# A change to a kernel

A Trainium2 kernel in raw Bass. Each change is traced through the code before it is run; then its result is given, and at the end why.

## The inputs

From the reference program:

~~~python
kernel_name = 'mk_flamingo_gated_d2_seqx_r8_d25e2c'
~~~

The reference program's inputs, by name, type and shape:

~~~text
x: float32 [8, 128, 256]
ctx_2048: float32 [8, 128, 256]
g_xattn: float32 [2]
g_ffn: float32 [2]
L0_xattn_ssm_kernel: float32 [16, 256]
L0_xattn_D: float32 [16]
L0_ffn_w_gate: float32 [256, 64]
L0_ffn_w_shared_up: float32 [256, 128]
L0_ffn_w_shared_down: float32 [64, 256]
L0_ffn_w_up: float32 [64, 256, 64]
L0_ffn_w_down: float32 [64, 32, 256]
L1_xattn_time_decay: float32 [256]
L1_xattn_time_first: float32 [256]
L1_ffn_gate_weight: float32 [8, 256]
L1_ffn_w_gate: float32 [8, 176, 256]
L1_ffn_w_up: float32 [8, 176, 256]
L1_ffn_w_down: float32 [8, 256, 176]
L1_ffn_w_shared_gate: float32 [352, 256]
L1_ffn_w_shared_up: float32 [352, 256]
L1_ffn_w_shared_down: float32 [256, 352]
~~~

## The kernel

This version passes the check below. Parts that the changes do not touch are left out, as marked.

~~~python
from contextlib import ExitStack
import concourse.bass as bass
from concourse import mybir
F32 = mybir.dt.float32
F32R = mybir.dt.float32r
BF16 = mybir.dt.bfloat16
U32 = mybir.dt.uint32
I32 = mybir.dt.int32
ALU = mybir.AluOpType
ACT = mybir.ActivationFunctionType
AX = mybir.AxisListType
P = 128
B, R, C = 8, 128, 256
NT = C // P
# ... lines 15 to 20 left out
CF = 352
KT = (CF + P - 1) // P
CP = KT * P
E0, H0, TOP0, CAP0, HS0 = 64, 32, 6, 128, 64
ES0 = E0 + HS0 // H0
CH0 = ES0 * H0 // CF
CE0 = CF // H0
UW0 = CH0 * 2 * CF
NK0 = CH0 * KT
E1, H1, TOP1, HS1 = 8, 176, 2, 352
CH1 = (E1 * H1 + HS1) // CF
UW1 = CH1 * 2 * CF
NK1 = CH1 * KT
# ... lines 34 to 43 stand in the diff
Y0 = 4
S_D, S_GATE, S_TD, S_FS = 0, HEADS, HEADS + 4, HEADS + 4 + NT
S_WG0 = S_FS + NT
S_WG1 = S_WG0 + NT * E0
SMALL = S_WG1 + NT * E1
def build(nc, small_d, x, ctx_t, ctx_rev, conv_pad, w0, w1, out):
    es = ExitStack()
    with es:
        def sb(name, shape, dt=F32, stack=es):
            return stack.enter_context(nc.sbuf_tensor(name, shape, dt))
        def pb(name, shape):
            return es.enter_context(nc.psum_tensor(name, shape, F32))
        def sem(name):
            return es.enter_context(nc.semaphore(name))
# ... lines 58 to 62 left out
        wg0 = small[:, S_WG0:S_WG1].rearrange("p (t e) -> p t e", t=NT)
        wg1 = small[:, S_WG1:SMALL].rearrange("p (t e) -> p t e", t=NT)
# ... lines 65 to 71 stand in the diff
        iota0 = sb("iota0", [P, E0])
        nhalf = sb("nhalf", [P, B])
        gt = sb("gt", [P, 4])
# ... lines 75 to 79 left out
        c1 = sb("c1", [P, NT])
# ... lines 81 to 85 left out
        xn = sb("xn", [P, C])
# ... lines 87 to 98 left out
        cr = sb("cr", [P, NT, B, R], stack=a_stage)
        qn = oc[:].rearrange("p t b r -> p (t b r)").rearrange("p (b c) -> p b c", b=B)
        stage0 = sb("stage0", [P, SL, PC0], stack=a_stage)
        a_stage.close()
        w1u_hi = sb("w1u_hi", [P, NT * UW1], F32R)
        w1u_lo = sb("w1u_lo", [P, NT * UW1], F32R)
        ct = sb("ct", [P, NT, B, R])
# ... lines 106 to 113 stand in the diff
        sb_ = sb("sb_", [P, NT, R + 1])
# ... lines 115 to 121 stand in the diff
        sc = sb("sc", [P, E0])
        v8 = sb("v8", [P, 8])
        i8 = sb("i8", [P, 8], U32)
        f8 = sb("f8", [P, 8])
        mask = sb("mask", [P, E0])
        maskb = sb("maskb", [P, E0], BF16)
# ... lines 128 to 130 left out
        msc = sb("msc", [P, E0])
        g = sb("g", [P, 2, ES0])
        nmx = sb("nmx", [P, 1])
        bst2 = sb("bst2", [P, 6])
        mv2 = sb("mv2", [P, 2])
# ... lines 136 to 148 stand in the diff
        def up1(low, t, a, b):
# ... lines 150 to 158 stand in the diff
        stage0_in = [sem(f"stage0_in{i}") for i in range(SL)]
        stage1_in = [sem(f"stage1_in{i}") for i in range(SL)]
        memset_ok, const_ok, iota_ok = sem("memset_ok"), sem("const_ok"), sem("iota_ok")
        passed_dve = sem("passed_dve")
        setup_dve, setup_act = sem("setup_dve"), sem("setup_act")
        s0_hi, s0_lo = sem("s0_hi"), sem("s0_lo")
        s1_hi, s1_lo = sem("s1_hi"), sem("s1_lo")
        qstep, qvar_ok, qrstd_ok, qn_ok = sem("qstep"), sem("qvar_ok"), sem("qrstd_ok"), sem("qn_ok")
        qT_ps, qT_ok = sem("qT_ps"), sem("qT_ok")
        toep_ok, z_dve, z_pool = sem("toep_ok"), sem("z_dve"), sem("z_pool")
        conv_ps, oc_ok = sem("conv_ps"), sem("oc_ok")
        prod_ok = sem("prod_ok")
        oT_ps, x1_ok = sem("oT_ps"), sem("x1_ok")
        ln_step, var_ok, rstd_ok, xn_ok = sem("ln_step"), sem("var_ok"), sem("rstd_ok"), sem("xn_ok")
        xT_ps, xT_ok, xT_hi_ok, xT_lo_ok = sem("xT_ps"), sem("xT_ok"), sem("xT_hi_ok"), sem("xT_lo_ok")
        lg_ps, nmx_ok, exp_ok, route, mask_ok = sem("lg_ps"), sem("nmx_ok"), sem("exp_ok"), sem("route"), sem("mask_ok")
        pos_ps, g_ok, run_ok = sem("pos_ps"), sem("g_ok"), sem("run_ok")
        up_ps, sil_ok, av_ok, hw_ok = sem("up_ps"), sem("sil_ok"), sem("av_ok"), sem("hw_ok")
        hT_ps, hT_hi_ok, hT_lo_ok, down_ps = sem("hT_ps"), sem("hT_hi_ok"), sem("hT_lo_ok"), sem("down_ps")
        x2_ok, x4_ok, pad_ok, hpad_ok = sem("x2_ok"), sem("x4_ok"), sem("pad_ok"), sem("hpad_ok")
        ln2_step, var2_ok, rstd2_ok, xn2_ok = sem("ln2_step"), sem("var2_ok"), sem("rstd2_ok"), sem("xn2_ok")
        kT_ps, ek_ok, ev_ok, wk, pk = sem("kT_ps"), sem("ek_ok"), sem("ev_ok"), sem("wk"), sem("pk")
        y_ok, yT_ps, x3_ok = sem("y_ok"), sem("yT_ps"), sem("x3_ok")
        block = es.enter_context(nc.Block())
        def dyn(t, b):
            if isinstance(b, int):
# ... lines 185 to 191 left out
        def _(sp):
# ... lines 193 to 195 left out
            def pieces0(grp):
                for k in range(SL):
                    if grp > 0:
                        sp.wait_ge(s0_lo, SL * (grp - 1) + k + 1)
                    at = (grp * SL + k) * PC0
# ... lines 201 to 208 left out
            for hg in range(2, NHG):
                pieces0(hg - 1)
                sp.wait_ge(toep_in, 16 * (hg - 1))
                sp.wait_ge(conv_ps, BLK * (hg - 1))
                toeplitz(hg, toep_in)
# ... lines 214 to 232 stand in the diff
            sp.wait_ge(out_done, 16 * B)
        @block.gpsimd
        def _(pool):
# ... lines 236 to 271 left out
            for k in range(SL):
                low0(SL * (NHG - 1) + k, k)
            def rstd(n):
                pool.wait_ge(var_ok, n + 1)
                pool.tensor_tensor(rs[:], ve[:], nhalf[:, 0:1], ALU.pow).then_inc(rstd_ok, 1)
            def rstd2(b):
                pool.wait_ge(var2_ok, b + 1)
# ... lines 279 to 290 stand in the diff
                                   av[:].rearrange("p (e h) -> p e h", e=CE0), grp, ALU.mult)\
                    .then_inc(hw_ok, 1)
            def low_up1(m, k):
                pool.wait_ge(s1_hi, m + 1)
                at = bass.ds(m * PCU1, PCU1)
                pool.tensor_tensor(w1u_lo[:, at], stage1[:, k, 0:PCU1], w1u_hi[:, at].bitcast(F32),
                                   ALU.subtract).then_inc(s1_lo, 1)
            def own_terms(b):
# ... lines 299 to 356 stand in the diff
                    n = 2 * i + (k + 2 + B)
                    rstd(n)
                    xT_low(n, k)
        @block.scalar
        def _(act):
# ... lines 362 to 369 left out
            for b in range(B):
                act.wait_ge(qT_ps, b + 1)
                act.activation(qt[:, :, b, :], M[b % 4][:, 0:C].rearrange("p (t r) -> p t r", t=NT),
                               ACT.Copy).then_inc(qT_ok, 1)
            with act.Fori(0, NHG) as grp:
                for k in range(SL):
                    act.wait_ge(stage0_in[k], 16 * (grp + 1))
                    act.activation(w0_hi[:, bass.ds((grp * SL + k) * PC0, PC0)], stage0[:, k, :],
# ... lines 378 to 386 stand in the diff
            def exp1(b):
                act.wait_ge(nmx_ok, b + 1)
# ... lines 389 to 461 stand in the diff
                return pe.transpose(dst, src, ident[:])
            pe.wait_ge(const_ok, 5)
            def q_turn(b):
# ... lines 465 to 467 left out
                for t in range(NT):
                    mm = turn(M[b % 4][:, t * P:(t + 1) * P], qn[:, b, t * P:(t + 1) * P])
# ... lines 470 to 488 left out
            def o_turn(b):
                if b >= 4:
                    pe.wait_ge(x1_ok, b - 3)
                for t in range(NT):
                    mm = turn(M[b % 4][:, t * P:(t + 1) * P], oc[:, t, b, :])
                mm.then_inc(oT_ps, 1)
            for b in range(B):
                o_turn(b)
            def pre(n):
# ... lines 498 to 521 stand in the diff
                parts = [(xT_hi, t, low) for t in range(NT) for low in (0, 1)] + [(xT_lo, t, 0) for t in range(NT)]
                for i, (xp, t, low) in enumerate(parts):
                    for half in range(2):
                        a = (2 * c + half) * CF
                        mm = pe.matmul(U[upar][:, half, 0:CF], xp[:, xpar, t, :], w(low, t, a, a + CF),
                                       start=(i == 0), stop=(i == len(parts) - 1))
# ... lines 528 to 619 stand in the diff
                ins.then_inc(s, 1)
                dve.wait_ge(s, value)
# ... lines 622 to 687 left out
            def tile_of(b):
                return dyn(xs, b)
# ... lines 690 to 695 left out
            def normed(n, b):
                if not (isinstance(n, int) and n == 0):
                    dve.wait_ge(xT_ps, n)
                dve.wait_ge(rstd_ok, n + 1)
                dve.tensor_scalar(xn[:], tile_of(b), mv[:, 0:1], rs[:, 0:1], ALU.subtract, ALU.mult)\
                    .then_inc(xn_ok, 1)
# ... lines 702 to 731 left out
            def route0(b):
                at = RT0 * b
                dve.wait_ge(exp_ok, b + 1)
                after(dve.tensor_scalar(sc[:], es0[:], 1.0, None, ALU.add), route, at + 1)
                after(dve.reciprocal(sc[:], sc[:]), route, at + 2)
                best(TOP0, E0, at + 2)
            def chosen0(b):
                chosen(TOP0, E0, RT0 * b + 2)
                dve.tensor_copy(maskb[:], mask[:]).then_inc(mask_ok, 1)
            def scores0(b):
                at = RT0 * b + 7
                dve.tensor_tensor(msc[:], mask[:], sc[:], ALU.mult).then_inc(route, 1)
                dve.tensor_reduce(den[:], v8[:, 0:TOP0], AX.X, ALU.add).then_inc(route, 1)
                dve.wait_ge(route, at + 2)
                dve.reciprocal(rden[:], den[:]).then_inc(route, 1)
            def weights0(b, par):
                at = RT0 * b + 10
                dve.wait_ge(pos_ps, b + 1)
                if not (isinstance(b, int) and b == 0):
                    dve.wait_ge(hw_ok, CH0 * b - CH0 + 1)
                dve.wait_ge(route, at)
                after(dve.scalar_tensor_tensor(out=g[:, par, 0:E0], in0=PS, scalar=float(CAP0), in1=msc[:],
                                               op0=ALU.is_lt, op1=ALU.mult), route, at + 1)
                dve.tensor_scalar(g[:, par, 0:E0], g[:, par, 0:E0], rden[:, 0:1], None, ALU.mult).then_inc(g_ok, 1)
                dve.tensor_tensor(run[:], run[:], maskb[:], ALU.add).then_inc(run_ok, 1)
# ... lines 757 to 769 stand in the diff
                dve.wait_ge(route, at + 10)
                after(dve.reciprocal(rden[:], den[:]), route, at + 11)
                dve.tensor_scalar(g[:, par, 0:E1], msc[:, 0:E1], rden[:, 0:1], None, ALU.mult).then_inc(g_ok, 1)
            def act0(q, par):
                dve.wait_ge(sil_ok, q + 1)
                if not (isinstance(q, int) and q == 0):
                    dve.wait_ge(hw_ok, q)
                dve.tensor_tensor(av[:], sil[:], U[par][:, 1, 0:CF], ALU.mult).then_inc(av_ok, 1)
            def act1(q, c, par, gpar):
                dve.wait_ge(sil_ok, q + 1)
                dve.wait_ge(hT_ps, q - 1)
                if c < CH1 - 1:
                    for e in range(2):
                        a = e * H1
                        ins = dve.scalar_tensor_tensor(out=hw[:, par, a:a + H1], in0=sil[:, a:a + H1],
                                                       scalar=g[:, gpar, 2 * c + e:2 * c + e + 1],
                                                       in1=U[par][:, 1, a:a + H1], op0=ALU.mult, op1=ALU.mult)
# ... lines 787 to 795 stand in the diff
                                         in1=tile_of(b), op0=ALU.mult, op1=ALU.add).then_inc(done, 1)
            def stats2(b):
                dve.wait_ge(x2_ok, b + 1)
                dve.sem_inc(passed_dve, 1)
                after(dve.bn_stats(bst2[:], tile_of(b)), ln2_step, 2 * b + 1)
            def variance2(b):
                after(dve.bn_aggr(mv2[:], bst2[:]), ln2_step, 2 * b + 2)
                dve.tensor_scalar(ve2[:], mv2[:, 1:2], LN_EPS, None, ALU.add).then_inc(var2_ok, 1)
            def normed2(b):
                dve.wait_ge(rstd2_ok, b + 1)
                dve.tensor_scalar(xn2[:], tile_of(b), mv2[:, 0:1], rs2[:, 0:1], ALU.subtract, ALU.mult)\
                    .then_inc(xn2_ok, 1)
            def scan(b, dst, src, ready):
                dve.wait_ge(*ready)
                for t in range(NT):
                    dve.tensor_tensor_scan(dst[:, t, 1:R + 1], dc[:, t:t + 1].to_broadcast([P, R]),
                                           src[:, t, :], 0.0, ALU.mult, ALU.add).then_inc(wk, 1)
            def with_own(b, own, s, count):
                dve.wait_ge(pk, PK * b + count)
                for t in range(NT):
# ... lines 816 to 937 stand in the diff
           L1_ffn_gate_weight, L1_ffn_w_gate, L1_ffn_w_up, L1_ffn_w_down, L1_ffn_w_shared_gate,
           L1_ffn_w_shared_up, L1_ffn_w_shared_down):
# ... lines 940 to 959 left out
    up0, sh0 = np.asarray(L0_ffn_w_up), np.asarray(L0_ffn_w_shared_up)
# ... lines 961 to 967 left out
    down1 = np.concatenate([np.asarray(L1_ffn_w_down).transpose(0, 2, 1).reshape(-1, C),
                            np.asarray(L1_ffn_w_shared_down).T])
# ... lines 970 to 985 left out
~~~

## The check

Each version is built for the chip and then run in the instruction-level simulator with its race detector on. The run must end, and the outputs must be finite and agree with the reference within bounds. A version can fail by a data race, a semaphore race, a deadlock, NaN or inf, wrong values, a read of memory that it has not written, or a refusal by the build. The simulator fills memory that was never written with NaN and refuses most reads of bytes that still belong to an earlier tile. The race detector takes semaphore waits and drains, with what follows from them, as order. Queue order serves between TensorE's matmuls and transposes, except in the row-tile case below; on another engine it does not order a compute instruction's write after an earlier compute instruction's read, whatever the distance. It also counts as data races, when nothing orders them, two engines on one PSUM bank and 32-partition quadrant, reads included; two matmuls from different row tiles of one tiling mode into one bank and quadrant; and two Pool instructions in which different Q7 cores both read or both write the same 16 partitions, the cores being counted from each operand's start partition. A wait on an engine's compute instruction covers its earlier compute instructions. Most reads of SBUF or PSUM bytes last written under another tensor's name are refused, padding included.

## Change 1, to the kernel above

~~~diff
--- before.py
+++ after.py
@@ -34,10 +34,16 @@
 Q1 = CH0 * B
 SL = 4
 PC0 = (NT * UW0 + NK0 * C) // (NHG * SL)
-NU1 = 2 * B
-PCU1 = NT * UW1 // NU1
-ND1 = 2 * SL
-PCD1 = NK1 * C // ND1
+PCU1 = NT * UW1 // (SL * B)
+NU1 = SL * B
+PCD1 = C
+ND1 = NK1
+DPR = (UW0 // 2) // C
+DP0 = ND1 - 2 * KT
+LAG = 3
+Q_END = Q1 + CH1 * B
+PIECES0 = (1, 2, 4, 5)
+SPLITS0 = (0, 1, 3, 4)
 RT0, RT1 = 11, 11
 WK = 10
 PK = 4
@@ -65,7 +71,7 @@
         xs = sb("xs", [P, B, C])
         w0_hi = sb("w0_hi", [P, NT * UW0 + NK0 * C], F32R)
         w0_lo = sb("w0_lo", [P, NT * UW0 + NK0 * C], F32R)
-        stage1 = sb("stage1", [P, SL, max(PCU1, PCD1)])
+        stage1 = sb("stage1", [P, SL, PCD1])
         ident = sb("ident", [P, P])
         tri = sb("tri", [P, P], BF16)
         ones = sb("ones", [P, P], BF16)
@@ -106,8 +112,8 @@
         sil = sb("sil", [P, CF])
         av = sb("av", [P, CF])
         hw = sb("hw", [P, 2, CP])
-        hT_hi = sb("hT_hi", [P, CP], F32R)
-        hT_lo = sb("hT_lo", [P, CP], F32R)
+        hT_hi = sb("hT_hi", [P, 2, CP], F32R)
+        hT_lo = sb("hT_lo", [P, 2, CP], F32R)
         ek = sb("ek", [P, NT, R])
         ev = sb("ev", [P, NT, R])
         sa = sb("sa", [P, NT, R + 1])
@@ -115,7 +121,7 @@
         xn2 = sb("xn2", [P, C])
         yt = xn2[:, :].rearrange("p (t r) -> p t r", t=NT)
         eq = sb("eq", [P, TOP0, E0])
-        xT = sb("xT", [P, 2, NT, R])
+        xT = sb("xT", [P, NT, R])
         xT_hi = sb("xT_hi", [P, 2, NT, R], F32R)
         xT_lo = sb("xT_lo", [P, 2, NT, R], F32R)
         es0 = sb("es0", [P, E0])
@@ -136,13 +142,12 @@
         ve2 = sb("ve2", [P, 1])
         rs2 = sb("rs2", [P, 1])
         U = [pb(f"U{i}", [P, 2, 512]) for i in range(2)]
-        HT = pb("HT", [P, 512])
+        HT = [pb(f"HT{i}", [P, 512]) for i in range(2)]
         DN = pb("DN", [P, 512])
         M0 = pb("M0", [P, 512])
-        M1 = pb("M1", [P, 512])
         Y = [U[0][:, 0, :], U[0][:, 1, :], U[1][:, 0, :], U[1][:, 1, :]]
-        M = [M0, M1, HT, DN]
-        XT, LG, PS = M0[:, 0:C], M0[:, C:C + E0], M0[:, C + E0:C + 2 * E0]
+        M = [M0, HT[0], HT[1], DN]
+        TURN, LG, PS = M0[:, 0:C], M0[:, C:C + E0], M0[:, C + E0:C + 2 * E0]
         LG1 = M0[:, C:C + E1]
         def up0(low, t, a, b):
             return (w0_hi, w0_lo)[low][:, t * UW0 + a:t * UW0 + b]
@@ -150,9 +155,10 @@
             return (w1u_hi, w1u_lo)[low][:, t * UW1 + a:t * UW1 + b]
         def down0(low, k):
             return (w0_hi, w0_lo)[low][:, NT * UW0 + k * C:NT * UW0 + (k + 1) * C]
-        D1_AT = NK1 * C
+        def down1_at(k):
+            return (k // DPR) * UW0 + (k % DPR) * C
         def down1(low, k):
-            return w0_hi[:, low * D1_AT + k * C:low * D1_AT + (k + 1) * C]
+            return (w0_hi, w0_lo)[low][:, down1_at(k):down1_at(k) + C]
         ctx_in = [sem(f"ctx_in{i}") for i in range(NT)]
         x_in, small_in, ct_in, out_done = sem("x_in"), sem("small_in"), sem("ct_in"), sem("out_done")
         toep0_in, toep_in = sem("toep0_in"), sem("toep_in")
@@ -214,19 +220,18 @@
             pieces0(NHG - 1)
             sp.wait_ge(x1_ok, B)
             sp.wait_ge(s0_lo, NHG * SL)
-            def piece1(m, k, at, width):
+            def piece1(k, at, width):
                 sp.dma_start(stage1[:, k, 0:width], w1[:, bass.ds(at, width)]).then_inc(stage1_in[k], 16)
             for k in range(SL):
-                piece1(k, k, k * PCU1, PCU1)
+                piece1(k, k * PCU1, PCU1)
             sp.dma_start(ct[:], ctx_t).then_inc(ct_in, 16)
-            with sp.Fori(1, NU1 // SL) as i:
+            with sp.Fori(1, B) as i:
                 for k in range(SL):
                     sp.wait_ge(s1_lo, SL * i + (k + 1 - SL))
-                    piece1(k, k, (SL * i + k) * PCU1, PCU1)
-            with sp.Fori(NU1 // SL, (NU1 + ND1) // SL) as i:
-                for k in range(SL):
-                    sp.wait_ge(s1_lo, SL * i + (k + 1 - SL))
-                    piece1(k, k, (SL * i + k) * PCD1 + (NT * UW1 - NU1 * PCD1), PCD1)
+                    piece1(k, (SL * i + k) * PCU1, PCU1)
+            for m in range(ND1):
+                sp.wait_ge(s1_lo, NU1 + m + 1 - SL)
+                piece1(m % SL, NT * UW1 + m * PCD1, PCD1)
             with sp.Fori(0, B) as b:
                 sp.wait_ge(x4_ok, b + 1)
                 sp.dma_start(out[bass.ds(b, 1)].rearrange("b r c -> r (b c)"), dyn(xs, b)).then_inc(out_done, 16)
@@ -279,12 +284,11 @@
                 pool.tensor_tensor(rs2[:], ve2[:], nhalf[:, 0:1], ALU.pow).then_inc(rstd2_ok, 1)
             def xT_low(n, par):
                 pool.wait_ge(xT_hi_ok, n + 1)
-                pool.tensor_tensor(xT_lo[:, par], xT[:, par], xT_hi[:, par].bitcast(F32), ALU.subtract)\
+                pool.tensor_tensor(xT_lo[:, par], xT[:], xT_hi[:, par].bitcast(F32), ALU.subtract)\
                     .then_inc(xT_lo_ok, 1)
-            def weigh(b, c, par):
-                q = CH0 * b + c
+            def weigh(q, c, par):
                 pool.wait_ge(av_ok, q + 1)
-                if c >= 2 or not (isinstance(b, int) and b == 0):
+                if not (isinstance(q, int) and q < 2):
                     pool.wait_ge(hT_ps, q - 1)
                 grp = g[:, par, c * CE0:(c + 1) * CE0].unsqueeze(2).to_broadcast([P, CE0, H0])
                 pool.tensor_tensor(hw[:, c % 2, 0:CF].rearrange("p (e h) -> p e h", e=CE0),
@@ -299,58 +303,70 @@
                 pool.wait_ge(ct_in, 16)
                 pool.wait_ge(ek_ok, b + 1)
                 pool.tensor_tensor(ev[:], ek[:], ctx_of(b), ALU.mult).then_inc(ev_ok, 1)
-            def scaled_sums(b):
-                pool.wait_ge(wk, WK * b + 4)
-                for s in (sb_, sa):
-                    pool.tensor_tensor(s[:, :, 0:R], s[:, :, 0:R], c1[:].unsqueeze(2).to_broadcast([P, NT, R]),
-                                       ALU.mult).then_inc(pk, 1)
+            def scaled_sum(b, s, count):
+                pool.wait_ge(wk, WK * b + count)
+                pool.tensor_tensor(s[:, :, 0:R], s[:, :, 0:R], c1[:].unsqueeze(2).to_broadcast([P, NT, R]),
+                                   ALU.mult).then_inc(pk, 1)
             def divided(b):
                 pool.wait_ge(wk, WK * b + WK)
                 pool.tensor_tensor(yt, ev[:], ek[:], ALU.mult).then_inc(pk, 1)
                 pool.wait_ge(pk, PK * b + 3)
                 pool.sem_inc(pk, 1)
                 pool.tensor_copy(yt[:, :, 0:1], ctx_of(b)[:, :, 0:1]).then_inc(y_ok, 1)
-            def tile0(b, par, first):
-                pool.wait_ge(g_ok, b + 1)
-                weigh(b, 0, par)
-                rstd(b + 1)
-                weigh(b, 1, par)
-                if not first:
-                    rstd2(b - 1)
-                xT_low(b + 1, 1 - par)
-                weigh(b, 2, par)
-                low_up1(2 * b, 2 * par)
-                weigh(b, 3, par)
-                if not first:
-                    own_terms(b - 1)
-                weigh(b, 4, par)
-                if not first:
-                    scaled_sums(b - 1)
-                low_up1(2 * b + 1, 2 * par + 1)
-                weigh(b, 5, par)
-                if not first:
-                    divided(b - 1)
+            def low_down1(k):
+                pool.wait_ge(s1_hi, NU1 + k + 1)
+                at = down1_at(k)
+                pool.tensor_tensor(w0_lo[:, at:at + C], stage1[:, k % SL, :], w0_hi[:, at:at + C].bitcast(F32),
+                                   ALU.subtract).then_inc(s1_lo, 1)
+            def step0(b, par, first, last):
+                q = CH0 * b + LAG
+                downs = iter(range(DP0))
+                for k in range(CH0):
+                    c, tile_par = (k + LAG) % CH0, par if k < CH0 - LAG else 1 - par
+                    if k == 0:
+                        if not first:
+                            rstd2(b - 1)
+                        rstd(b + 1)
+                    if k == 1:
+                        xT_low(b + 1, 1 - par)
+                    if k == 3 and not first:
+                        scaled_sum(b - 1, sb_, 2)
+                    if k == 3 and not last:
+                        pool.wait_ge(g_ok, b + 2)
+                    if k == 5 and not first:
+                        divided(b - 1)
+                    if c >= LAG or not last:
+                        weigh(q + k, c, tile_par)
+                    if k == 2 and not first:
+                        own_terms(b - 1)
+                    if k == 3 and not first:
+                        scaled_sum(b - 1, sa, 4)
+                    if last:
+                        for m in range(2 if k < 3 else 1):
+                            low_down1(next(downs))
+                    elif k in PIECES0:
+                        j = PIECES0.index(k)
+                        low_up1(SL * b + (SL + j), j)
             rstd(0)
             xT_low(0, 0)
-            tile0(0, 0, True)
+            pool.wait_ge(g_ok, 1)
+            for c in range(LAG):
+                weigh(c, c, 0)
+            for j in range(SL):
+                low_up1(j, j)
+            step0(0, 0, True, False)
             with pool.Fori(0, (B - 2) // 2) as i:
                 for k in range(2):
-                    tile0(2 * i + (k + 1), 1 - k, False)
-            tile0(B - 1, 1, False)
-            def low_down1(k):
-                pool.wait_ge(s1_hi, NU1 + k + 1)
-                at = k * PCD1
-                pool.tensor_tensor(w0_hi[:, D1_AT + at:D1_AT + at + PCD1], stage1[:, k % SL, 0:PCD1],
-                                   w0_hi[:, at:at + PCD1].bitcast(F32), ALU.subtract).then_inc(s1_lo, 1)
-            for k in range(4):
+                    step0(2 * i + (k + 1), 1 - k, False, False)
+            step0(B - 1, 1, False, True)
+            rstd2(B - 1)
+            rstd(B + 1)
+            for k in range(DP0, ND1):
                 low_down1(k)
-            rstd(B + 1)
-            for k in range(4, ND1):
-                low_down1(k)
-            rstd2(B - 1)
             xT_low(B + 1, 1)
             own_terms(B - 1)
-            scaled_sums(B - 1)
+            scaled_sum(B - 1, sb_, 2)
+            scaled_sum(B - 1, sa, 4)
             divided(B - 1)
             with pool.Fori(0, (B - 2) // 2) as i:
                 for k in range(2):
@@ -378,9 +394,9 @@
                                    ACT.Copy).then_inc(s0_hi, 1)
             def turned(n, par):
                 act.wait_ge(xT_ps, n + 1)
-                act.activation(xT[:, par].rearrange("p t r -> p (t r)"), XT, ACT.Copy).then_inc(xT_ok, 1)
+                act.activation(xT[:].rearrange("p t r -> p (t r)"), TURN, ACT.Copy).then_inc(xT_ok, 1)
                 act.wait_ge(xT_ok, n + 1)
-                act.activation(xT_hi[:, par], xT[:, par], ACT.Copy).then_inc(xT_hi_ok, 1)
+                act.activation(xT_hi[:, par], xT[:], ACT.Copy).then_inc(xT_hi_ok, 1)
             def exp0(b):
                 act.wait_ge(lg_ps, b + 1)
                 act.activation(es0[:], LG, ACT.Exp, scale=-1.0).then_inc(exp_ok, 1)
@@ -389,73 +405,81 @@
                 act.activation(es0[:, 0:E1], LG1, ACT.Exp, bias=nmx[:, 0:1]).then_inc(exp_ok, 1)
             def ek_of(b):
                 act.wait_ge(kT_ps, b + 1)
-                act.activation(ek[:].rearrange("p t r -> p (t r)"), M1[:, 0:C], ACT.Exp).then_inc(ek_ok, 1)
+                act.activation(ek[:].rearrange("p t r -> p (t r)"), TURN, ACT.Exp).then_inc(ek_ok, 1)
             def silu(q, par, read):
                 act.wait_ge(up_ps, q + 1)
                 if not (isinstance(q, int) and q == 0):
                     act.wait_ge(read, q)
                 act.activation(sil[:], U[par][:, 0, 0:CF], ACT.Silu).then_inc(sil_ok, 1)
-            def high(q):
+            def high(q, par):
                 act.wait_ge(hT_ps, q + 1)
-                if not (isinstance(q, int) and q == 0):
-                    act.wait_ge(down_ps, q)
-                act.activation(hT_hi[:], HT[:, 0:CP], ACT.Copy).then_inc(hT_hi_ok, 1)
-            def split_piece(b, j, k, loads):
-                act.wait_ge(stage1_in[k], 16 * loads)
-                act.activation(w1u_hi[:, bass.ds((2 * b + j) * PCU1, PCU1)], stage1[:, k, 0:PCU1], ACT.Copy)\
+                if not (isinstance(q, int) and q < 2):
+                    act.wait_ge(down_ps, q - 1)
+                act.activation(hT_hi[:, par], HT[par][:, 0:CP], ACT.Copy).then_inc(hT_hi_ok, 1)
+            def split_up1(group, j):
+                act.wait_ge(stage1_in[j], 16 * (group + 1))
+                act.activation(w1u_hi[:, bass.ds((SL * group + j) * PCU1, PCU1)], stage1[:, j, 0:PCU1], ACT.Copy)\
                     .then_inc(s1_hi, 1)
-            def tile0(b, par, first, last, loads):
-                for c in range(CH0):
-                    q = CH0 * b + c
-                    silu(q, c % 2, av_ok)
-                    if not (first and c == 0):
-                        high(q - 1)
-                    if c == 0:
-                        split_piece(b, 0, 2 * par, loads)
-                    if c == 1:
+            def split_down1(k):
+                act.wait_ge(stage1_in[k % SL], 16 * (B + k // SL + 1))
+                act.activation(w0_hi[:, down1_at(k):down1_at(k) + C], stage1[:, k % SL, :], ACT.Copy)\
+                    .then_inc(s1_hi, 1)
+            def step0(b, par, first, last):
+                q = CH0 * b + LAG
+                downs = iter(range(DP0))
+                for k in range(CH0):
+                    silu(q + k, (k + LAG) % 2, hw_ok if last and k > CH0 - LAG else av_ok)
+                    high(q + (k - 2), (k + LAG) % 2)
+                    if k == 0:
                         turned(b + 1, 1 - par)
-                    if c == 2:
+                    if last:
+                        for m in range(2 if k < 3 else 1):
+                            split_down1(next(downs))
+                    elif k in SPLITS0:
+                        split_up1(b + 1, SPLITS0.index(k))
+                    if k == 1:
                         if last:
                             exp1(0)
                         else:
                             exp0(b + 1)
                         if not first:
                             ek_of(b - 1)
-                    if c == 4:
-                        split_piece(b, 1, 2 * par + 1, loads)
             turned(0, 0)
             exp0(0)
-            tile0(0, 0, True, False, 1)
+            for c in range(LAG):
+                silu(c, c % 2, av_ok)
+            high(0, 0)
+            for j in range(SL):
+                split_up1(0, j)
+            step0(0, 0, True, False)
             with act.Fori(0, (B - 2) // 2) as i:
                 for k in range(2):
-                    tile0(2 * i + (k + 1), 1 - k, False, False, i + (k + 1))
-            tile0(B - 1, 1, False, True, B // 2)
-            def split_down1(k):
-                act.wait_ge(stage1_in[k % SL], 16 * (NU1 // SL + k // SL + 1))
-                act.activation(w0_hi[:, k * PCD1:(k + 1) * PCD1], stage1[:, k % SL, 0:PCD1], ACT.Copy)\
-                    .then_inc(s1_hi, 1)
-            def tile1(b, par, first, last):
-                for c in range(CH1):
-                    q = CH1 * b + (Q1 + c)
-                    silu(q, (CH1 * par + c) % 2, av_ok if first and c == 0 else hw_ok)
-                    high(q - 1)
-                    if first and c < 2:
-                        for k in range(4 * c, 4 * c + 4):
-                            split_down1(k)
-                    if c == 1 and not last:
+                    step0(2 * i + (k + 1), 1 - k, False, False)
+            step0(B - 1, 1, False, True)
+            def step1(b, par, first, last):
+                q = CH1 * b + (Q1 + LAG)
+                for k in range(CH1 if not last else CH1 - LAG):
+                    upar = (CH1 * par + LAG + k) % 2
+                    silu(q + k, upar, hw_ok)
+                    high(q + (k - 2), upar)
+                    if k == 0 and not last:
                         turned(b + (B + 1), 1 - par)
-                    if c == 2:
+                    if first and k < 2:
+                        for m in range(DP0 + KT * k, DP0 + KT * (k + 1)):
+                            split_down1(m)
+                    if k == 1:
                         if not last:
                             exp1(b + 1)
                         if first:
                             ek_of(B - 1)
                 if last:
-                    high(q)
-            tile1(0, 0, True, False)
+                    high(Q_END - 2, (Q_END - 2) % 2)
+                    high(Q_END - 1, (Q_END - 1) % 2)
+            step1(0, 0, True, False)
             with act.Fori(0, (B - 2) // 2) as i:
                 for k in range(2):
-                    tile1(2 * i + (k + 1), 1 - k, False, False)
-            tile1(B - 1, 1, False, True)
+                    step1(2 * i + (k + 1), 1 - k, False, False)
+            step1(B - 1, 1, False, True)
         @block.tensor
         def _(pe):
             def turn(dst, src):
@@ -498,24 +522,24 @@
                 pe.wait_ge(xn_ok, n + 1)
                 if isinstance(n, int) and n == 0:
                     pe.wait_ge(x1_ok, B)
-                else:
-                    pe.wait_ge(g_ok, n)
                 for t in range(NT):
-                    mm = turn(XT[:, t * P:(t + 1) * P], xn[:, t * P:(t + 1) * P])
+                    mm = turn(TURN[:, t * P:(t + 1) * P], xn[:, t * P:(t + 1) * P])
                 mm.then_inc(xT_ps, 1)
-            def logits(n, par, w, dst):
+            def logits(n, w, dst):
                 pe.wait_ge(xT_ok, n + 1)
+                if not (isinstance(n, int) and n == 0):
+                    pe.wait_ge(exp_ok, n)
                 for t in range(NT):
-                    mm = pe.matmul(dst, xT[:, par, t, :], w[:, t, :], start=(t == 0), stop=(t == NT - 1))
+                    mm = pe.matmul(dst, xT[:, t, :], w[:, t, :], start=(t == 0), stop=(t == NT - 1))
                 mm.then_inc(lg_ps, 1)
             def places(b):
                 pe.wait_ge(mask_ok, b + 1)
                 pe.wait_ge(run_ok, b + 1)
                 pe.matmul(PS, tri[:], maskb[:], start=True, stop=False)
                 pe.matmul(PS, ones[:], run[:], start=False, stop=True).then_inc(pos_ps, 1)
-            def up(q, n, xpar, c, upar, w):
+            def up(q, n, xpar, c, upar, w, read):
                 if not (isinstance(q, int) and q < 2):
-                    pe.wait_ge(hw_ok, q - 1)
+                    pe.wait_ge(read, q - 1)
                 if c == 0:
                     pe.wait_ge(xT_hi_ok, n + 1)
                     pe.wait_ge(xT_lo_ok, n + 1)
@@ -528,92 +552,99 @@
                 mm.then_inc(up_ps, 1)
             def turn_h(q, par):
                 pe.wait_ge(hw_ok, q + 1)
-                if not (isinstance(q, int) and q == 0):
-                    pe.wait_ge(hT_lo_ok, q)
+                if not (isinstance(q, int) and q < 2):
+                    pe.wait_ge(hT_lo_ok, q - 1)
                 for k in range(KT):
-                    mm = turn(HT[:, k * P:(k + 1) * P], hw[:, par, k * P:(k + 1) * P])
+                    mm = turn(HT[par][:, k * P:(k + 1) * P], hw[:, par, k * P:(k + 1) * P])
                 mm.then_inc(hT_ps, 1)
-            def down(q, c, chunks, w, free):
+            def down(q, par, c, chunks, w, free=None):
                 pe.wait_ge(hT_lo_ok, q + 1)
                 if free:
                     pe.wait_ge(*free)
                 for k in range(KT):
                     for i, (h, low) in enumerate(((hT_hi, 0), (hT_hi, 1), (hT_lo, 0))):
-                        mm = pe.matmul(DN[:, 0:C], h[:, k * P:(k + 1) * P], w(low, c * KT + k),
+                        mm = pe.matmul(DN[:, 0:C], h[:, par, k * P:(k + 1) * P], w(low, c * KT + k),
                                        start=(c == 0 and k == 0 and i == 0),
                                        stop=(c == chunks - 1 and k == KT - 1 and i == 2))
                 mm.then_inc(down_ps, 1)
             def kT(b):
                 pe.wait_ge(xn2_ok, b + 1)
+                pe.wait_ge(xT_ok, b + 3)
                 for t in range(NT):
-                    mm = turn(M1[:, t * P:(t + 1) * P], xn2[:, t * P:(t + 1) * P])
+                    mm = turn(TURN[:, t * P:(t + 1) * P], xn2[:, t * P:(t + 1) * P])
                 mm.then_inc(kT_ps, 1)
             def yT(b):
                 pe.wait_ge(y_ok, b + 1)
                 for t in range(NT):
-                    mm = turn(M1[:, t * P:(t + 1) * P], yt[:, t, :])
+                    mm = turn(TURN[:, t * P:(t + 1) * P], yt[:, t, :])
                 mm.then_inc(yT_ps, 1)
-            def tile0(b, par, first, last):
-                for c in range(CH0):
-                    q = CH0 * b + c
-                    up(q, b, par, c, c % 2, up0)
-                    if first and c == 0:
-                        places(0)
-                    if c >= 2 or not first:
-                        at = (c - 2) % CH0
-                        down(q - 2, at, CH0, down0, (x2_ok, b) if at == 0 and not first else None)
-                    if c == 2 and not first:
-                        kT(b - 1)
-                    if c > 0 or not first:
-                        turn_h(q - 1, (c - 1) % 2)
-                    if c == 1:
+            def step0(b, par, first, last):
+                q = CH0 * b + LAG
+                for k in range(CH0):
+                    c = (k + LAG) % CH0
+                    if k < CH0 - LAG:
+                        up(q + k, b, par, c, c % 2, up0, av_ok)
+                    elif last:
+                        if c == 0:
+                            pe.wait_ge(s1_lo, NU1)
+                        up(q + k, b + 1, 1 - par, c, c % 2, up1, hw_ok if c >= 2 else av_ok)
+                    else:
+                        up(q + k, b + 1, 1 - par, c, c % 2, up0, av_ok)
+                    turn_h(q + (k - 2), c % 2)
+                    if k == 1:
+                        if not first:
+                            kT(b - 1)
+                        logits(b + 1, wg1 if last else wg0, LG1 if last else LG)
+                    down(q + (k - LAG), (c + 1) % 2, k, CH0, down0, (x2_ok, b) if k == 0 and not first else None)
+                    if k == 0:
                         pre(b + 1)
-                    if c == 2:
-                        logits(b + 1, 1 - par, wg1 if last else wg0, LG1 if last else LG)
-                    if c == CH0 - 1:
-                        if not last:
-                            places(b + 1)
-                        if not first:
-                            yT(b - 1)
+                    if k == CH0 - LAG and not last:
+                        places(b + 1)
+                if not first:
+                    yT(b - 1)
             pre(0)
-            logits(0, 0, wg0, LG)
+            logits(0, wg0, LG)
             pe.wait_ge(s0_lo, NHG * SL)
-            tile0(0, 0, True, False)
+            for c in range(LAG):
+                up(c, 0, 0, c, c % 2, up0, av_ok)
+                if c == 0:
+                    places(0)
+            turn_h(0, 0)
+            step0(0, 0, True, False)
             with pe.Fori(0, (B - 2) // 2) as i:
                 for k in range(2):
-                    tile0(2 * i + (k + 1), 1 - k, False, False)
-            tile0(B - 1, 1, False, True)
-            def tile1(b, par, first, last):
-                for c in range(CH1):
-                    q = CH1 * b + (Q1 + c)
-                    upar = (CH1 * par + c) % 2
-                    up(q, b + B, par, c, upar, up1)
-                    if c < 2 and first:
-                        down(q - 2, c + CH0 - 2, CH0, down0, None)
-                    else:
-                        if first and c == 2:
-                            pe.wait_ge(s1_lo, NU1 + ND1)
-                        at = (c - 2) % CH1
-                        down(q - 2, at, CH1, down1, None if at else (x2_ok, B) if first else (x4_ok, b))
-                    if first and c == 2:
-                        kT(B - 1)
-                    turn_h(q - 1, 1 - upar)
-                    if c == 1 and not last:
+                    step0(2 * i + (k + 1), 1 - k, False, False)
+            step0(B - 1, 1, False, True)
+            def step1(b, par, first, last):
+                q = CH1 * b + (Q1 + LAG)
+                for k in range(CH1 if not last else CH1 - LAG):
+                    c, own = (k + LAG) % CH1, k < CH1 - LAG
+                    upar = (CH1 * par + LAG + k) % 2
+                    up(q + k, b + (B if own else B + 1), par if own else 1 - par, c, upar, up1, hw_ok)
+                    turn_h(q + (k - 2), upar)
+                    if k == 1:
+                        if first:
+                            kT(B - 1)
+                        if not last:
+                            logits(b + (B + 1), wg1, LG1)
+                    if first:
+                        pe.wait_ge(s1_lo, NU1 + KT * (k + 1))
+                    down(q + (k - LAG), 1 - upar, k, CH1, down1,
+                         None if k else (x2_ok, B) if first else (x4_ok, b))
+                    if k == 0 and not last:
                         pre(b + (B + 1))
-                    if c == 2 and not last:
-                        logits(b + (B + 1), 1 - par, wg1, LG1)
-                    if first and c == CH1 - 1:
-                        yT(B - 1)
-                if last:
-                    down(q - 1, CH1 - 2, CH1, down1, None)
-                    turn_h(q, upar)
-                    down(q, CH1 - 1, CH1, down1, None)
-            pe.wait_ge(s1_lo, NU1)
-            tile1(0, 0, True, False)
+                if first:
+                    yT(B - 1)
+            step1(0, 0, True, False)
             with pe.Fori(0, (B - 2) // 2) as i:
                 for k in range(2):
-                    tile1(2 * i + (k + 1), 1 - k, False, False)
-            tile1(B - 1, 1, False, True)
+                    step1(2 * i + (k + 1), 1 - k, False, False)
+            step1(B - 1, 1, False, True)
+            for c in range(CH1 - LAG, CH1):
+                q = Q_END - CH1 + c
+                if c < CH1 - 1:
+                    turn_h(q + 1, (q + 1) % 2)
+                down(q, q % 2, c, CH1, down1)
         @block.vector
         def _(dve):
             def after(ins, s, value):
@@ -757,13 +788,15 @@
             def logit_max(b):
                 dve.wait_ge(lg_ps, b + (B + 1))
                 dve.tensor_reduce(nmx[:], LG1, AX.X, ALU.max, negate=True).then_inc(nmx_ok, 1)
-            def route1(b, par):
+            def route1(b):
                 at = RT1 * b + RT0 * B
                 dve.wait_ge(exp_ok, b + (B + 1))
                 after(dve.tensor_reduce(den[:], es0[:, 0:E1], AX.X, ALU.add), route, at + 1)
                 after(dve.reciprocal(rden[:], den[:]), route, at + 2)
                 after(dve.tensor_scalar(sc[:, 0:E1], es0[:, 0:E1], rden[:, 0:1], None, ALU.mult), route, at + 3)
                 best(TOP1, E1, at + 3)
+            def weights1(b, par):
+                at = RT1 * b + RT0 * B
                 chosen(TOP1, E1, at + 3)
                 dve.tensor_tensor(msc[:, 0:E1], mask[:, 0:E1], sc[:, 0:E1], ALU.mult).then_inc(route, 1)
                 dve.tensor_reduce(den[:], v8[:, 0:TOP1], AX.X, ALU.add).then_inc(route, 1)
@@ -787,9 +820,10 @@
                 else:
                     ins = dve.tensor_tensor(hw[:, par, 0:CF], sil[:], U[par][:, 1, 0:CF], ALU.mult)
                 ins.then_inc(hw_ok, 1)
-            def low(q):
+            def low(q, par):
                 dve.wait_ge(hT_hi_ok, q + 1)
-                dve.tensor_tensor(hT_lo[:], HT[:, 0:CP], hT_hi[:].bitcast(F32), ALU.subtract).then_inc(hT_lo_ok, 1)
+                dve.tensor_tensor(hT_lo[:, par], HT[par][:, 0:CP], hT_hi[:, par].bitcast(F32), ALU.subtract)\
+                    .then_inc(hT_lo_ok, 1)
             def add(q, b, gate, done):
                 dve.wait_ge(down_ps, q)
                 dve.scalar_tensor_tensor(out=tile_of(b), in0=DN[:, 0:C], scalar=gt[:, gate:gate + 1],
@@ -816,122 +850,134 @@
                     dve.scalar_tensor_tensor(out=own[:, t, :], in0=own[:, t, :], scalar=c2[:, t:t + 1],
                                              in1=s[:, t, 0:R], op0=ALU.mult, op1=ALU.add).then_inc(wk, 1)
             def inverse(b, t):
-                dve.wait_ge(wk, WK * b + 5 + t)
+                dve.wait_ge(wk, WK * b + 6)
                 dve.reciprocal(ek[:, t, :], ek[:, t, :]).then_inc(wk, 1)
             def add_y(b):
                 dve.wait_ge(yT_ps, b + 1)
-                dve.scalar_tensor_tensor(out=tile_of(b), in0=M1[:, 0:C], scalar=gt[:, 1:2],
+                dve.scalar_tensor_tensor(out=tile_of(b), in0=TURN, scalar=gt[:, 1:2],
                                          in1=tile_of(b), op0=ALU.mult, op1=ALU.add).then_inc(x3_ok, 1)
-            def tile0(b, par, first, last):
-                q = CH0 * b
+            def step0(b, par, first, last):
+                q = CH0 * b + LAG
+                def act_of(k):
+                    c = (k + LAG) % CH0
+                    if last and k >= CH0 - LAG:
+                        act1(q + k, c, c % 2, 1 - par)
+                    else:
+                        act0(q + k, c % 2)
+                def low_of(k):
+                    low(q + (k - 2), (k + LAG) % 2)
+                if not first:
+                    stats2(b - 1)
+                    variance2(b - 1)
                 if last:
                     stats(B, 0, x3_ok, 1)
                 else:
                     stats(b + 1, b + 1, x1_ok, B)
-                act0(q, 0)
-                if last:
-                    normed(B, 0)
-                else:
-                    normed(b + 1, b + 1)
+                act_of(0)
                 if not first:
-                    low(q - 1)
-                act0(q + 1, 1)
-                if not first:
-                    add(q, b - 1, 2, x2_ok)
-                    stats2(b - 1)
-                low(q)
-                if not first:
-                    variance2(b - 1)
                     normed2(b - 1)
-                act0(q + 2, 0)
-                low(q + 1)
+                normed(b + 1, 0 if last else b + 1)
+                low_of(0)
+                act_of(1)
+                low_of(1)
                 if last:
                     logit_max(0)
-                act0(q + 3, 1)
+                    route1(0)
+                else:
+                    route0(b + 1)
+                act_of(2)
+                low_of(2)
+                if last:
+                    weights1(0, 1 - par)
+                else:
+                    chosen0(b + 1)
                 if not first:
                     scan(b - 1, sb_, ek, (ek_ok, b))
-                low(q + 2)
                 if not last:
-                    route0(b + 1)
-                else:
-                    route1(0, 1 - par)
+                    scores0(b + 1)
+                act_of(3)
                 if not first:
                     scan(b - 1, sa, ev, (ev_ok, b))
-                act0(q + 4, 0)
-                low(q + 3)
-                if not last:
-                    chosen0(b + 1)
+                low_of(3)
                 if not first:
                     with_own(b - 1, ek, sb_, 1)
+                if not last:
+                    weights0(b + 1, 1 - par)
+                act_of(4)
+                if not first:
                     inverse(b - 1, 0)
-                    with_own(b - 1, ev, sa, 2)
-                act0(q + 5, 1)
+                low_of(4)
                 if not first:
                     inverse(b - 1, 1)
-                if not last:
-                    scores0(b + 1)
-                low(q + 4)
-                if not last:
-                    weights0(b + 1, 1 - par)
+                    with_own(b - 1, ev, sa, 2)
+                act_of(5)
+                low_of(5)
+                add(q + LAG, b, 2, x2_ok)
                 if not first:
                     add_y(b - 1)
             route0(0)
             chosen0(0)
             scores0(0)
             weights0(0, 0)
-            tile0(0, 0, True, False)
+            for c in range(LAG):
+                act0(c, c % 2)
+            low(0, 0)
+            step0(0, 0, True, False)
             with dve.Fori(0, (B - 2) // 2) as i:
                 for k in range(2):
-                    tile0(2 * i + (k + 1), 1 - k, False, False)
-            tile0(B - 1, 1, False, True)
-            def tile1(b, par, first, last):
-                q = CH1 * b + Q1
+                    step0(2 * i + (k + 1), 1 - k, False, False)
+            step0(B - 1, 1, False, True)
+            def step1(b, par, first, last):
+                q = CH1 * b + (Q1 + LAG)
                 last_b = B - 1
+                def act_of(k):
+                    act1(q + k, (k + LAG) % CH1, (CH1 * par + LAG + k) % 2, par if k < CH1 - LAG else 1 - par)
+                def low_of(k):
+                    low(q + (k - 2), (CH1 * par + LAG + k) % 2)
+                if first:
+                    stats2(last_b)
+                    variance2(last_b)
                 if not last:
                     stats(b + (B + 1), b + 1, x3_ok, b + 2)
-                act1(q, 0, CH1 * par % 2, par)
+                act_of(0)
+                if first:
+                    normed2(last_b)
                 if not last:
                     normed(b + (B + 1), b + 1)
-                low(q - 1)
-                act1(q + 1, 1, (CH1 * par + 1) % 2, par)
-                if first:
-                    add(q, last_b, 2, x2_ok)
-                    stats2(last_b)
-                else:
-                    add(q, b - 1, 3, x4_ok)
-                low(q)
-                if first:
-                    variance2(last_b)
-                    normed2(last_b)
-                act1(q + 2, 2, (CH1 * par) % 2, par)
-                low(q + 1)
-                if not last:
-                    logit_max(b + 1)
-                act1(q + 3, 3, (CH1 * par + 1) % 2, par)
+                low_of(0)
+                act_of(1)
+                low_of(1)
+                if last:
+                    low_of(2)
+                    low_of(3)
+                    add(Q_END, b, 3, x4_ok)
+                    return
+                logit_max(b + 1)
+                route1(b + 1)
+                low_of(2)
+                weights1(b + 1, 1 - par)
+                act_of(2)
                 if first:
                     scan(last_b, sb_, ek, (ek_ok, B))
                     scan(last_b, sa, ev, (ev_ok, B))
-                low(q + 2)
-                if not last:
-                    route1(b + 1, 1 - par)
+                act_of(3)
+                low_of(3)
                 if first:
                     with_own(last_b, ek, sb_, 1)
                     inverse(last_b, 0)
-                    with_own(last_b, ev, sa, 2)
-                act1(q + 4, 4, (CH1 * par) % 2, par)
+                act_of(4)
+                low_of(4)
                 if first:
                     inverse(last_b, 1)
-                low(q + 3)
+                    with_own(last_b, ev, sa, 2)
+                add(q + 2, b, 3, x4_ok)
                 if first:
                     add_y(last_b)
-                if last:
-                    low(q + 4)
-                    add(q + CH1, b, 3, x4_ok)
-            tile1(0, 0, True, False)
+            step1(0, 0, True, False)
             with dve.Fori(0, (B - 2) // 2) as i:
                 for k in range(2):
-                    tile1(2 * i + (k + 1), 1 - k, False, False)
-            tile1(B - 1, 1, False, True)
+                    step1(2 * i + (k + 1), 1 - k, False, False)
+            step1(B - 1, 1, False, True)
 _SHAPE = (B, R, C)
 def kernel(x, ctx_2048, g_xattn, g_ffn, L0_xattn_ssm_kernel, L0_xattn_D, L0_ffn_w_gate, L0_ffn_w_shared_up,
            L0_ffn_w_shared_down, L0_ffn_w_up, L0_ffn_w_down, L1_xattn_time_decay, L1_xattn_time_first,
~~~

### Trace

1. The diff, hunk by hunk.
 - Constants: PCU1 = 7040/32 = 220, NU1 = 32, PCD1 = 256, ND1 = 15, DPR = 8, DP0 = 9, LAG = 3, Q_END = 88.
 - Buffers: stage1 becomes [P,4,256], hT_hi/hT_lo gain two slots, and xT becomes single.
 - PSUM: HT becomes two banks, M1 goes, and TURN, LG and PS all lie in M0.
 - down1 now lies in w0_hi and w0_lo at `down1_at(k)`.
 - SP: 32 up pieces, then 15 down pieces through stage1.
 - Pool: weigh by q, scaled_sum split in two, low_down1 into w0_lo, and step0 starting at chunk 3.
 - Act: silu/high/splits in steps that straddle tiles; ek_of reads TURN.
 - PE: up takes a `read` semaphore; turn_h trails by 2 and down by 3.
 - DVE: route1/weights1 split; the last step0 runs act1 for q = 48, 49, 50.

2. Space. U takes 4 banks, HT 2, DN 1 and M0 1, which is 8. In SBUF, stage1 falls from 7680 to 4096 bytes, hT rises by 3072 and xT falls by 1024. The net is a decrease.

3. Does down1 overwrite weights still in use? k = 0..7 covers columns 0..2047 and k = 8..14 covers 4224..6015. Chunks 0, 1 and 2 of up0 are columns 0..2111 of each UW0 = 4224 row. Their last use is up(42..44). In the last step0, Act runs silu(45), waiting `up_ps` 46, before split_down1(0), and Pool's write waits `s1_hi`. down0 starts at 8448. The ranges and the order hold.

4. Stage slots. Piece m waits s1_lo >= m-3, so the low part of m-4 is done, and that followed the high part. Down piece m waits 32+m-3. Act waits 16*(group+1), then 16*(8+k//4+1). Last step0: split_down1(4) at k=2 needs low_down1(0), which Pool issues at k=0 after weigh(45). split_down1(12) needs low_down1(8) at Pool k=5, and split_down1(13) needs low_down1(9) after rstd(9), whose var_ok 10 comes from stats at the head of DVE step1. There is no cycle. PE's `NU1 + KT*(k+1)` gives 35, 38, 41, 44, 47, which matches the three pieces of each chunk.

5. Single xT. turned(b+1) follows silu(6b+3). up_ps then covers up(6b), which had waited `xT_lo_ok` for tile b, so Pool's read is past. xT_ps b+2 covers logits(b). Both reads are closed.

6. Is M0 free of collisions, as the Trainium skill's page "PSUM — Partial Sum Buffer" requires per bank and quadrant? pre(b+1) waits xn_ok, which covers DVE's weights0 and add_y of earlier steps. kT waits `xT_ok, b + 3`, that is, turned of the current step. logits waits exp_ok. places(b+1) must follow ek_of(b-1). down(q) at k=3 closes this: it waits hT_lo_ok q+1, which needs high(q), issued on Act at k=2 after ek_of at k=1. yT waits y_ok, which needs wk 10b, incremented after weights0's read. M0 is ordered.

7. U banks and parities. up(q) in layer 0 waits av_ok q-1, so act0(q-2) has read U. At the seam, up(48) waits av_ok 47, up(49) waits av_ok 48, up(50) waits hw_ok 49. In step1 with b=1, q=56 and upar = (5+3)%2 = 0; this agrees. hT slots: high(q) waits down_ps q-1, turn_h waits hT_lo_ok q-1. These are right for two slots.

8. DVE scan counters. wk in a tile: 2, 4, 6, then inverse 7 and 8, then 9 and 10. inverse waits 6; scaled_sum waits 2 and 4; divided waits 10. pk 1 for with_own(ek) comes after own_terms on Pool, so ek is read before it is rewritten.

9. hw_ok has two sources. Pool's weigh increments it for q = 0..47, DVE's act1 from q = 48. Is the 48th increment always weigh(47)? In step0(7), Pool issues weigh(47) at k=2. It waits av_ok 48 and hT_ps 46. DVE's act_of(3) is act1(48). It waits `sil_ok, q + 1` = 49 and `hT_ps, q - 1` = 47.

10. What stands behind those waits:
 - hT_ps 47 is turn_h(46), which waits hw_ok 47, so weigh(46) only.
 - sil_ok 49 is silu(48). At k=3 the condition `last and k > CH0 - LAG` is 3 > 3, false, so it waits av_ok 48, a DVE increment by act0(47), and up_ps 49.
 - up(48) waits s1_lo 32 (step0(6)), av_ok 47, and xT_lo_ok 9, from Pool at k=1 before weigh(46).
 - Act's split_down1(4), (5) before silu(48) need low_down1(0), (1), from Pool k=0.
 - DVE before act1(48): act0(47) waits hw_ok 47; low(45), weights1(0) and scan(6, sb_) wait route, hT_hi_ok and ek_ok. Nothing there depends on Pool work after weigh(47). The helpers best and chosen are left out, but their arguments carry route counts only.

11. Did the old order differ? There, act1(48) came after add_y(6) on DVE, which waited yT_ps, which waited y_ok from divided(6), issued on Pool after weigh(47). That chain ordered the two sources. Now add_y(6) comes after act_of(5), and Pool's own_terms(6) result `ev_ok` is first awaited after act_of(3). The chain is gone.

12. Consequence. weigh(47) and act1(48) are unordered, and each increments hw_ok from 47. PE at k=4 runs turn_h(47), which waits `hw_ok, q + 1` = 48. Either increment can satisfy it. If DVE's comes first, PE reads hw[:,1] while Pool still writes it. Earlier waits on 47 are unaffected, and the waits on 49 need both.

13. Could the data race on hw[:,1] be named instead? It follows from the same missing order, through the ambiguous wait. The ambiguous wait itself is the direct fault. Nothing earlier in steps 2 to 8 fails, and no deadlock appears. The forecast is a semaphore race on hw_ok at the layer seam.

Verdict before the run: it fails with a semaphore race (chance of passing: 8 in 100).

### Result

The version failed with a data race.

~~~text
RaceCondition: Single-core race (core 0)
READ(g) without proper synchronization with prior op WRITE(g) which is DVE instruction #494, but this READ is only synchronized with DVE instructions through #493.
Prior Instruction I-3946 : DVE TensorScalarPtr out=[dt.float32@g_set:[[132, 128], [1, 8]]] in=[dt.float32@msc_set:[[64, 128], [1, 8]], dt.float32@rden_set:[[1, 128], [1, 1]]] op0=AluOpType.mult reverse0=False op1=AluOpType.bypass reverse1=False apply_transpose=False is_tensor_scalar_addr=False is_scalar_tensor_tensor=False is_tensor_tensor_scan=False negate_second_output=False  update:S[g_ok]++1
Current Instruction I-3952 : DVE TensorScalarPtr wait:S[hT_ps]>=47 out=[dt.float32@hw_set:[[768, 128], [1, 176]]] in=[dt.float32@sil_set:[[352, 128], [1, 176]], dt.float32@g_set:[[132, 128], [1, 1]], dt.float32@U0_set+512:[[1024, 128], [1, 176]]] op0=AluOpType.mult reverse0=False op1=AluOpType.mult reverse1=False apply_transpose=False is_tensor_scalar_addr=False is_scalar_tensor_tensor=True is_tensor_tensor_scan=False negate_second_output=False 
~~~

## Trying a fix

The message pairs two DVE instructions: the last `tensor_scalar` of `weights1(0)` writes `g` (#494, `g_ok`), and `act1(48)` reads it, with `hT_ps` 47. `weights1` awaits its `reciprocal`, but not that write. `act1(48)` waits `sil_ok` 49 and `hT_ps` 47, which rest on `act0(47)` and `weigh(46)`, both unaffected by the write. The old order put `act0` calls between; the new `act_of` runs `act1` right afterwards, and `step1` repeats this with `act_of(2)`. Awaiting `g_ok` 9 + b inside `weights1` serves every reader. Steps 9 to 12 also found a separate fault: `weigh(47)` and `act1(48)` both raise `hw_ok` from 47, so `turn_h(47)` may count the wrong one. `act1(48)` must first await `hw_ok` 48.

~~~diff
--- before.py
+++ after.py
@@ -803,5 +803,6 @@
                 dve.wait_ge(route, at + 10)
                 after(dve.reciprocal(rden[:], den[:]), route, at + 11)
-                dve.tensor_scalar(g[:, par, 0:E1], msc[:, 0:E1], rden[:, 0:1], None, ALU.mult).then_inc(g_ok, 1)
+                after(dve.tensor_scalar(g[:, par, 0:E1], msc[:, 0:E1], rden[:, 0:1], None, ALU.mult),
+                      g_ok, b + (B + 1))
             def act0(q, par):
                 dve.wait_ge(sil_ok, q + 1)
@@ -810,4 +811,6 @@
                 dve.tensor_tensor(av[:], sil[:], U[par][:, 1, 0:CF], ALU.mult).then_inc(av_ok, 1)
             def act1(q, c, par, gpar):
+                if isinstance(q, int) and q == Q1:
+                    dve.wait_ge(hw_ok, q)
                 dve.wait_ge(sil_ok, q + 1)
                 dve.wait_ge(hT_ps, q - 1)
~~~

Eight `weights0` calls precede `weights1(b)`, so `g_ok` reaches 9 + b with its own write, and the wait covers both readers. `hw_ok` 48 puts `act1(48)` after `weigh(47)`, which needs `av_ok` 48 from the earlier `act0(47)` and `hT_ps` 46; Pool reaches it before `own_terms(6)`, so no cycle forms. No buffer grows and no count that a wait uses changes. The remaining risk is another hidden race among the reordered steps or in the left-out helpers. Chance of passing: 77 in 100.

The patched version passed the check.

The run passes, so the reported fault is gone and no further one shows; it was not run on a chip. The `g_ok` wait cures the missing order at the layer seam and at the tile seams in `step1`. The `hw_ok` 48 wait closes steps 9 to 12's fault by the code, but no run tested it alone. Correction: in `step0`, `act1` does not run "right afterwards": `scan(b - 1, sb_, ...)` stands between; only `step1` is direct. The patch gives up issuing that scan before the write completes, and `act1(48)` before `weigh(47)` completes.

## Why change 1 failed

The check does not count DVE queue order as completion, and the Trainium skill's page "VectorE: DVE Perf Modes" agrees: DRAIN does not make a same-engine read-after-write safe. On trn2 a `[P,1]` scalar was read stale; one intervening op removed that. Formerly the later `act0` increments of `av_ok`, and in `tile1` the `hw_ok` increment of `act1(q + 4)`, carried the write through silu. In `step1` stale gates are a danger on a chip (not run).

The trace in hindsight. Step 13's forecast is false as to the message: it names a semaphore race on `hw_ok`, and the run reports a data race on `g`. Step 10 stopped short. It says "low(45), weights1(0) and scan(6, sb_) wait route, hT_hi_ok and ek_ok", so it placed `weights1` shortly before `act1(48)`, yet asked only about Pool's progress. It never asked who orders `scalar=g[:, gpar, ...]` after the write with `.then_inc(g_ok, 1)`. Step 13's "Nothing earlier in steps 2 to 8 fails" left `g` untested, since no step checked that pair.

The fault that steps 9 to 12 name holds on recount, but the run stopped on `g` first, so no message bears it out. Step 13's other candidate, a data race on `hw[:,1]`, is not the reported one either; the tensor is `g`.

To carry over. When a change takes away the round trip through other engines that stood between a write and a later read on one engine other than TensorE, trace the waits that now stand between the two back to the exact instruction each proves complete, per-partition scalar operands included.
